# A change to a kernel

A Trainium2 kernel in Tile. Each change is traced through the code before it is run; then its result is given, and at the end why.

## The reference

~~~python
import numpy as np
import jax
import jax.numpy as jnp
def _softmax(x, axis=-1):
    return jax.nn.softmax(x, axis=axis)
def _gelu(x):
    return jax.nn.gelu(x, approximate=True)
def _silu(x):
    return jax.nn.silu(x)
def _sigmoid(x):
    return jax.nn.sigmoid(x)
def _layernorm(x, axis=-1, eps=1e-5):
    m = jnp.mean(x, axis=axis, keepdims=True)
    v = jnp.var(x, axis=axis, keepdims=True)
    return (x - m) / jnp.sqrt(v + eps)
def _scatter_add(tgt, idx, src, axis=0):
    return tgt.at[idx].add(src)
def _segment_sum(src, seg, n):
    return jax.ops.segment_sum(src, seg, n)
kernel_name = 'mk_rec_standalone_d1_rec_572006'
def setup_inputs(seed: int = 0):
    np.random.seed(seed)
    _w = jnp.asarray
    def _rec_inputs():
        import jax
        import jax.numpy as jnp
        _rk = jax.random.key(seed)
        r_x = -0.000520686 + 1.00062 * jax.random.normal(jax.random.fold_in(_rk, 1), (1024, 512), jnp.float32)
        return r_x
    r_x = _rec_inputs()
    def _L0_rec_setup():
        import jax, jax.numpy as jnp
        import numpy as np
        FEATURE_SIZE = 512
        MODEL_SIZE = 512
        EMBEDDING_SIZE = 64
        BATCH = 4096
        key = jax.random.key(seed)
        k_x, k_w, k_lw, k_lb = jax.random.split(key, 4)
        x = jax.random.normal(k_x, (BATCH, FEATURE_SIZE), dtype=jnp.float32)
        weight = jax.random.uniform(k_w, (EMBEDDING_SIZE, FEATURE_SIZE, MODEL_SIZE), dtype=jnp.float32)
        bound = 1.0 / np.sqrt(FEATURE_SIZE)
        lin_w = jax.random.uniform(k_lw, (MODEL_SIZE, FEATURE_SIZE), dtype=jnp.float32, minval=-bound, maxval=bound)
        lin_b = jax.random.uniform(k_lb, (MODEL_SIZE,), dtype=jnp.float32, minval=-bound, maxval=bound)
        return {'x': x, 'weight': weight, 'lin_w': lin_w, 'lin_b': lin_b}
    _L0_rec_all = _L0_rec_setup()
    _L0_rec_in = {k: v for k, v in _L0_rec_all.items() if k in ('weight', 'lin_w', 'lin_b', )}
    del _L0_rec_all
    return {
        "r_x": r_x,
        "L0_rec_weight": _L0_rec_in["weight"],
        "L0_rec_lin_w": _L0_rec_in["lin_w"],
        "L0_rec_lin_b": _L0_rec_in["lin_b"],
    }
def reference(r_x, L0_rec_weight, L0_rec_lin_w, L0_rec_lin_b):
    import jax
    import jax.numpy as jnp
    def _L0_rec_ref(x, weight, lin_w, lin_b):
        import jax, jax.numpy as jnp
        import numpy as np
        FEATURE_SIZE = 512
        MODEL_SIZE = 512
        EMBEDDING_SIZE = 64
        BATCH = 4096
        out_lin = x @ lin_w.T + lin_b
        xv = jnp.einsum('bf,efm->bem', x, weight)
        zp = jnp.einsum('bf,efm->bem', jnp.square(x), jnp.square(weight))
        interaction = 0.5 * jnp.sum(jnp.square(xv) - zp, axis=1)
        return out_lin + interaction
    y = _L0_rec_ref(r_x, L0_rec_weight, L0_rec_lin_w, L0_rec_lin_b)
    return y
~~~

## The kernel

This version passes the check below. Lines that stand in the diff are not repeated here, as marked.

~~~python
import heapq
from collections import defaultdict
from contextlib import ExitStack
from types import SimpleNamespace
import concourse.bass as bass
import concourse.tile as tile
from concourse import mybir
from concourse.bass import ts
from concourse._compat import with_exitstack
F32 = mybir.dt.float32
AF = mybir.ActivationFunctionType
# ... lines 12 to 22 stand in the diff
        self.ops = []
        self.writer = {}
        self.readers = defaultdict(list)
    def add(self, costs, emit, reads=(), writes=(), key=None, land=0.0, both=False):
        op = SimpleNamespace(
            n=len(self.ops), costs=costs, emit=emit, key=key, land=land,
            deps=set(), succ=[], latest=None, end=None, both=both,
        )
        for r in reads:
            if r in self.writer:
                op.deps.add(self.writer[r])
        for w in writes:
            op.deps.update(self.readers[w])
            if w in self.writer:
                op.deps.add(self.writer[w])
        for r in reads:
            self.readers[r].append(op.n)
# ... lines 40 to 45 stand in the diff
        chain = sorted((o for o in ops if o.key is not None), key=lambda o: o.key)
        t = 0.0
        for o in chain:
            o.latest = t
            t += o.costs[PE]
# ... lines 51 to 56 stand in the diff
            o = stack.pop()
# ... lines 58 to 64 stand in the diff
                if not waiting[d]:
                    stack.append(ops[d])
        left = [len(o.deps) for o in ops]
        pending = {e: set() for e in (PE, ACT, DVE, POOL, SP)}
# ... lines 69 to 80 stand in the diff
            heapq.heappush(times, free[e])
            heapq.heappush(times, running[e].end + self.HOP)
        for o in ops:
            if not left[o.n]:
# ... lines 85 to 95 stand in the diff
                o = ops[n]
                if len(o.costs) > 1 and e == DVE and o.latest + late - now > spare:
                    continue
                until = now + o.costs[e]
                if not any(
                    now + 1e-6 < at[u] < until - 0.2
                    and ops[u].latest < o.latest
                    and ops[u].latest + late < until + 0.1
                    for u in at
                ):
                    return o
            return None
        while len(done) < len(ops):
            now = heapq.heappop(times)
            moved = True
            while moved:
                moved = False
                for e in pending:
                    if free[e] > now + 1e-6:
                        continue
                    o = pick(e, now)
                    if o is None:
# ... lines 118 to 124 stand in the diff
                        over = free[POOL] - now
                        cost += 0.9 * over
                        longer(POOL, 0.35 * over)
                    elif e == POOL and free[DVE] > now + 0.1 and running[DVE].both:
                        over = free[DVE] - now
                        cost += 0.5 * over
                        longer(DVE, 0.9 * over)
                    free[e] = now + cost
                    running[e] = o
                    o.end = free[e] + o.land
                    heapq.heappush(times, free[e])
                    heapq.heappush(times, o.end + self.HOP)
                    for f in o.costs:
                        pending[f].discard(o.n)
                    done.append((o, e))
                    for x in o.succ:
                        left[x] -= 1
# ... lines 142 to 147 stand in the diff
    tc: tile.TileContext,
    xT: bass.AP,
    weight: bass.AP,
    lin_wT: bass.AP,
    lin_b: bass.AP,
# ... lines 153 to 168 stand in the diff
    )
    ps = ctx.enter_context(
        tc.tile_pool(name="ps", bufs=1, space=bass.MemoryType.PSUM)
# ... lines 172 to 394 stand in the diff
        outer_psum("b1", 0)
        product(7, b2, False)
# ... lines 397 to 409 stand in the diff
                w_squares(g, "w21")
            if i == 7:
                outer_sum(g, 3)
            if i == 4:
# ... lines 414 to 477 stand in the diff
def kernel(r_x, L0_rec_weight, L0_rec_lin_w, L0_rec_lin_b):
    import numpy as np
    import concourse.bacc as bacc
# ... lines 481 to 493 stand in the diff
    nc = bacc.Bacc("TRN2", target_bir_lowering=False, num_devices=1)
    args = [
        nc.dram_tensor(n, a.shape, F32, kind="ExternalInput").ap()
        for n, a in arrays.items()
    ]
    shape = (arrays["xT"].shape[1], arrays["lin_wT"].shape[1])
    args.append(nc.dram_tensor("out", shape, F32, kind="ExternalOutput").ap())
    with tile.TileContext(nc) as tc:
        kernel_body(tc, *args)
    r = run_bass_kernel_spmd(nc, [arrays], core_ids=[0])
    return r.results[0]["out"]
~~~

## The check

Each version is built for the chip and then run in the instruction-level simulator with its race detector on. The run must end, and the outputs must be finite and agree with the reference within bounds. A version can fail by a data race, a semaphore race, a deadlock, NaN or inf, wrong values, a read of memory that it has not written, or a refusal by the build. The simulator fills memory that was never written with NaN and refuses most reads of bytes that still belong to an earlier tile. Tile gives a tile its slot at its first write; tiles of one tag take their slots in the order in which the code first writes them, while other ready work may be reordered; a deadlock over slots is found when the kernel is built.

## Change 1, to the kernel above

~~~diff
--- before.py
+++ after.py
@@ -12,11 +12,21 @@
 ALU = mybir.AluOpType
 AX = mybir.AxisListType
 P = 128
-G = 2
+SEG = 128
 ORDER = (1, 6, 2, 7, 4, 5, 3)
+HK = (1, 6, 2, 7, 4, 3)
 SLOT = {1: 0, 7: 1, 2: 2, 4: 3, 5: 4, 6: 5, 3: 6}
 PLACE = {5: -6, 3: -2, 1: 0, 6: 3, 2: 4, 7: 6, 4: 9}
+HSLOT = {
+    19: 0, 11: 1, 12: 2, 17: 3, 2: 4, 0: 5, 10: 6, 14: 7, 7: 8, 4: 9, 16: 10, 9: 11,
+    15: 12, 5: 13, 1: 14, 18: 15, 3: 16, 8: 17, 13: 18, 6: 19,
+}
+HSEQ = (17, 10, 0, 19, 7, 4, 6, 3, 14, 16, 9, 1, 18, 11, 12, 8, 2, 15, 5, 13)
+HLEAD = 3
+AHEAD = 20.0
 PE, DVE, ACT, POOL, SP = "PE", "DVE", "ACT", "POOL", "SP"
+def groups(n_m):
+    return [16, 16] + [24] * ((n_m - 32) // 24)
 class Plan:
     HOP = 0.18
     def __init__(self):
@@ -40,6 +50,9 @@
         for w in writes:
             self.writer[w], self.readers[w] = op.n, []
         op.deps.discard(op.n)
+        op.after = max((self.ops[d].after for d in op.deps), default=-1e9)
+        if key is not None:
+            op.key = op.after = max(key, op.after + 1e-6)
         self.ops.append(op)
     def order(self, spare=4.0):
         ops = self.ops
@@ -51,6 +64,7 @@
         for o in reversed(ops):
             for d in o.deps:
                 ops[d].succ.append(o.n)
+            o.waits = [ops[d] for d in o.deps if o.key is None or ops[d].key is None]
         waiting = [len(o.succ) for o in ops]
         stack = [o for o in ops if not o.succ]
         while stack:
@@ -58,7 +72,8 @@
             latest = t if o.latest is None else o.latest
             cost = min(o.costs.values()) + o.land + self.HOP
             for x in o.succ:
-                latest = min(latest, ops[x].latest - cost)
+                if o.key is None or ops[x].key is None:
+                    latest = min(latest, ops[x].latest - cost)
             o.latest = latest
             for d in o.deps:
                 waiting[d] -= 1
@@ -69,12 +84,12 @@
         free = dict.fromkeys(pending, 0.0)
         running = dict.fromkeys(pending)
         times = [self.HOP]
-        done, late, nxt = [], 0.0, 0
+        done, late = [], 0.0
         def release(o):
             for e in o.costs:
                 pending[e].add(o.n)
         def ready(o):
-            return max([0.0] + [ops[d].end for d in o.deps]) + self.HOP
+            return max([0.0] + [d.end for d in o.waits]) + self.HOP
         def longer(e, by):
             free[e] += by
             running[e].end += by
@@ -85,11 +100,9 @@
                 release(o)
         def pick(e, now):
             if e == PE:
-                if nxt < len(chain):
-                    o = chain[nxt]
-                    if not left[o.n] and ready(o) <= now + 1e-6:
-                        return o
-                return None
+                able = [n for n in pending[e]
+                        if ops[n].latest < now - late + AHEAD and ready(ops[n]) <= now + 1e-6]
+                return ops[min(able, key=lambda n: ops[n].key)] if able else None
             at = {n: ready(ops[n]) for n in pending[e]}
             for n in sorted((n for n in at if at[n] <= now + 1e-6),
                             key=lambda n: (ops[n].latest, n)):
@@ -118,7 +131,6 @@
                         continue
                     moved = True
                     if e == PE:
-                        nxt += 1
                         late = max(late, now - o.latest)
                     cost = o.costs[e]
                     if e == DVE and o.both and free[POOL] > now + 0.1:
@@ -142,6 +154,23 @@
                         if not left[x]:
                             release(ops[x])
         return done
+class Reg:
+    def __init__(self, tile, off, n, *outer):
+        self.tile, self.off, self.n, self.outer = tile, off, n, outer
+        self.size = n
+        offs = [off]
+        for step, count in outer:
+            self.size *= count
+            offs = [o + step * k for o in offs for k in range(count)]
+        unit = tile.unit
+        self.atoms = tuple(sorted({
+            (tile.name, a) for o in offs for a in range(o // unit, (o + n - 1) // unit + 1)
+        }))
+    @property
+    def ap(self):
+        t = self.tile.ap
+        free = [list(x) for x in self.outer] + [[1, self.n]]
+        return bass.AP(tensor=t.tensor, offset=t.offset + self.off, ap=[list(t.ap[0])] + free)
 @with_exitstack
 def kernel_body(
     ctx: ExitStack,
@@ -153,16 +182,15 @@
     out: bass.AP,
 ):
     nc = tc.nc
-    NG, NQ, _, NCB, KH, N = weight.shape
     B = xT.shape[1]
+    F = xT.shape[0]
     M = out.shape[1]
-    NB = B // P
-    NK = 2 * KH
-    MG = M // NG
-    MI = MG // 4
-    E = N // MI
-    H = B // 2
-    Q = B // 4
+    E = weight.shape[0] // (F * M)
+    NB, NK, KH, N = B // P, F // P, F // P // 2, 512
+    H, Q = B // 2, B // 4
+    GROUPS = groups(M)
+    WIDE = max(GROUPS) // 2 * E
+    V = WIDE // 3
     sb = ctx.enter_context(tc.tile_pool(name="sb", bufs=1))
     dram = ctx.enter_context(
         tc.tile_pool(name="dram", bufs=1, space=bass.MemoryType.DRAM)
@@ -172,223 +200,269 @@
     )
     ctx.enter_context(tc.manual_schedule())
     buf = {}
-    def make(name, shape, pool=sb):
-        buf[name] = pool.tile(shape, F32, tag=name, name=name)
+    def make(name, size, pool=sb, unit=SEG):
+        t = pool.tile([P, size], F32, tag=name, name=name)
+        buf[name] = SimpleNamespace(name=name, ap=t[:, :], unit=unit, size=size, psum=pool is ps)
         return name
-    def ring(tag, n, shape, pool=sb):
-        names = [make(f"{tag}_{i}", shape, pool) for i in range(n)]
+    def reg(name, off=0, n=None, *outer):
+        t = buf[name]
+        return Reg(t, off, t.size - off if n is None else n, *outer)
+    def ring(names):
         state = [0]
         def take():
             state[0] += 1
-            return names[(state[0] - 1) % n]
+            return names[(state[0] - 1) % len(names)]
         return take
-    half = [P, 2, N]
     for i in range(1, 8):
-        make(f"X{i}", [P, 7, Q])
+        make(f"X{i}", 20 * P if i in HK else 7 * Q)
     for q in ("w11", "w12", "w21", "w22a", "w22b", "T1", "T2"):
-        for c in range(NCB):
-            make(f"{q}.{c}", half)
-    for pos in range(4):
-        make(f"oa{pos}", half)
-        make(f"ob{pos}", half)
-    t_ring = {k: ring(f"t{k}", 2, [P, N]) for k in range(1, 5)}
-    p5_ring, p53_ring = ring("p5", 2, half), ring("p53", 3, half)
-    c_ring, wsq_ring = ring("c", 3, half), ring("wsq", 2, half)
-    make("b1", [P, G, N], ps)
-    make("b3", [P, G, N], ps)
-    b2_ring = ring("b2", 2, [P, G, N], ps)
-    acc_ring = ring("acc", 2, [P, NB, MG])
-    w2_sum = sb.tile([P, NK, M], F32, tag="w2_sum", name="w2_sum")
-    bias = sb.tile([P, M], F32, tag="bias", name="bias_sb")
+        make(q, KH * WIDE)
+    make("oa", 4 * WIDE)
+    make("ob", 4 * WIDE)
+    make("c", 4 * WIDE)
+    t_ring = ring([make(f"t{k}", 12 * V) for k in range(2)])
+    p5_ring = ring([make(f"p5_{k}", WIDE) for k in range(2)])
+    p53_ring = ring([make(f"p53_{k}", WIDE) for k in range(2)])
+    wsq_ring = ring([make(f"wsq{k}", WIDE) for k in range(2)])
+    for name in ("b1", "b3", "b2_0", "b2_1"):
+        make(name, 2 * N, ps, N)
+    b2_ring = ring(["b2_0", "b2_1"])
+    acc_ring = ring([make(f"acc{k}", NB * max(GROUPS), sb, 4) for k in range(2)])
+    make("w2_sum", NK * M, sb, 4)
+    make("bias", M)
     acc_dram = dram.tile([P, NB, M], F32, tag="accd", name="accd")
     lin_dram = dram.tile([P, NB, M], F32, tag="lind", name="lind")
     plan = Plan()
     engines = {DVE: nc.vector, POOL: nc.gpsimd}
-    PAIR = 1.72
-    def two_input(o, a, b, sub, size=1024, psum=False):
-        costs = {DVE: 0.08 + 1.06 * size / 1024}
+    MM = 0.0034 + 0.8550 / N
+    def mm_cost(n):
+        return 0.0034 + 2 * 0.42665 * n / N
+    def tt(o, a, b, sub=False, only=None):
+        psum = a.tile.psum or b.tile.psum
+        costs = {DVE: 0.08 + 1.06 * o.size / 1024}
         if not psum:
-            costs[POOL] = 0.14 + 2.19 * size / 1024
+            costs[POOL] = 0.14 + 2.19 * o.size / 1024
         def emit(e):
             f = engines[e].tensor_sub if sub else engines[e].tensor_add
-            f(o, a, b)
-        return costs, emit
-    def whole(o, a, b, sub=False, only=None, psum=False):
-        costs, emit = two_input(buf[o], buf[a], buf[b], sub, psum=psum)
-        plan.add({e: c for e, c in costs.items() if only in (None, e)}, emit, (a, b), (o,),
-                 both=not psum)
-    def act(o, i, func, reads, writes, cost=1.04):
+            f(o.ap, a.ap, b.ap)
+        plan.add({e: c for e, c in costs.items() if only in (None, e)}, emit,
+                 a.atoms + b.atoms, o.atoms, both=not psum)
+    def copy(o, i, negative=False):
         def emit(_):
-            if func is None:
-                nc.scalar.copy(o, i)
+            if negative:
+                nc.scalar.activation(o.ap, i.ap, AF.Copy, scale=-1.0)
             else:
-                nc.scalar.activation(o, i, func)
-        plan.add({ACT: cost}, emit, reads, writes)
-    def reduce(o, i, reads, writes):
-        plan.add(
-            {DVE: 1.14},
-            lambda _: nc.vector.tensor_reduce(
-                o, i.rearrange("p a (m e) -> p a m e", e=E), axis=AX.X, op=ALU.add
-            ),
-            reads, writes,
-        )
+                nc.scalar.copy(o.ap, i.ap)
+        plan.add({ACT: 0.19 + 0.00083 * o.size}, emit, i.atoms, o.atoms)
+    def square(o, i):
+        plan.add({ACT: 0.22 + 0.00083 * o.size},
+                 lambda _: nc.scalar.activation(o.ap, i.ap, AF.Square), i.atoms, o.atoms)
+    def reduce(o, i, writes):
+        def emit(_):
+            x = i.ap
+            if len(x.shape) == 3:
+                x = x.rearrange("p a (m e) -> p a m e", e=E)
+            else:
+                x = x.rearrange("p (m e) -> p m e", e=E)
+            nc.vector.tensor_reduce(o, x, axis=AX.X, op=ALU.add)
+        plan.add({DVE: 0.08 + 1.06 * i.size / 1024}, emit, i.atoms, writes)
     def dma(o, i, reads, writes, cost=2.4, land=1.5, queue=nc.sync):
         plan.add({SP: cost}, lambda _: queue.dma_start(o, i), reads, writes, land=land)
+    def dma_add(o, i, rows, reads, writes):
+        token = ("token", len(plan.ops))
+        def emit(_):
+            nc.gpsimd.dma_start(o, i, accum_op=ALU.add)
+        plan.add({POOL: 1.0}, emit, reads, (token,))
+        plan.add({SP: 2.9 * rows / 1024}, None, reads + (token,) + writes, writes, land=2.5)
+    def mm(o, x, w, start, key):
+        plan.add(
+            {PE: mm_cost(w.n) * len(o)},
+            lambda _: [
+                nc.tensor.matmul(a.ap, b.ap, w.ap, start=start, stop=True,
+                                 skip_group_check=True)
+                for a, b in zip(o, x)
+            ],
+            sum((r.atoms for r in (*x, w, *o)), ()), sum((r.atoms for r in o), ()), key=key,
+        )
     x_src = xT.rearrange("(p k) b -> p k b", k=NK)
     lw_src = lin_wT.rearrange("(p k) m -> p k m", k=NK)
-    nc.gpsimd.dma_start(bias, lin_b.partition_broadcast(P))
+    nc.gpsimd.dma_start(reg("bias").ap, lin_b.partition_broadcast(P))
+    def x_in(h, q, r=None):
+        n = (h * 2 + q) * 2
+        name, off = ("oa", n * H) if n < 6 else ("ob", (n - 6) * H)
+        return reg(name, off, KH * H) if r is None else reg(name, off + r * H, H)
     for k in range(NK):
         q, r = divmod(k, KH)
         for h in range(2):
-            name = f"oa{2 * h + q}"
-            dma(buf[name][:, r, :], x_src[:, k, ts(h, H)], (), ((name, r),),
-                1.2, 2.0, nc.sync if h == 0 else nc.scalar)
-        dma(buf[f"ob{q}"][:, r, :], lw_src[:, k, :], (), ((f"ob{q}", r),), 1.2, 2.0)
+            o = x_in(h, q, r)
+            dma(o.ap, x_src[:, k, ts(h, H)], (), o.atoms, 1.2, 2.0,
+                nc.sync if h == 0 else nc.scalar)
+        o = reg("ob", KH * H + k * M, M)
+        dma(o.ap, lw_src[:, k, :], (), o.atoms, 1.2, 2.0)
     lin_banks = ["b1", "b3", "b2_0", "b2_1"]
     for k in range(NK):
         q, r = divmod(k, KH)
         for g, bank in enumerate(lin_banks):
-            h = g // 2
-            def emit(_, k=k, q=q, r=r, g=g, h=h, bank=bank):
-                for j in range(G):
+            x = x_in(g // 2, q, r)
+            w = reg("ob", KH * H + k * M, M)
+            def emit(_, k=k, g=g, bank=bank, x=x, w=w):
+                for j in range(2):
                     nc.tensor.matmul(
-                        buf[bank][:, j, :],
-                        buf[f"oa{2 * h + q}"][:, r, ts((g * G + j) % (NB // 2), P)],
-                        buf[f"ob{q}"][:, r, :],
-                        start=(k == 0),
-                        stop=(k == NK - 1),
+                        reg(bank, j * N, N).ap, x.ap[:, ts((g * 2 + j) % (NB // 2), P)], w.ap,
+                        start=(k == 0), stop=(k == NK - 1),
                     )
-            plan.add({PE: PAIR}, emit, ((f"oa{2 * h + q}", r), (f"ob{q}", r)),
-                     (bank,), key=-1000 + 4 * k + g)
+            plan.add({PE: 2 * mm_cost(N)}, emit, x.atoms + w.atoms, reg(bank).atoms,
+                     key=-1000 + 4 * k + g)
     for g, bank in enumerate(lin_banks):
-        o = ("ob2", "ob3", "c_0", "c_1")[g]
-        for j in range(G):
-            costs, emit = two_input(buf[o][:, j, :], buf[bank][:, j, :], bias, False, 512, True)
-            plan.add(costs, emit, (bank,), ((o, j),))
-        dma(lin_dram[:, ts(g, G), :], buf[o], ((o, 0), (o, 1)), (o,))
-    def block4(i):
-        return buf[f"X{i}"][:, 0:4, :].rearrange("p (k q) b -> p k (q b)", k=2)
-    a_buf = {"A11": "oa0", "A12": "oa1", "A21": "oa2", "A22": "oa3"}
-    def a_parts(*names):
-        return tuple((a_buf[n], r) for n in names if n in a_buf for r in range(KH)) + tuple(
-            n for n in names if n not in a_buf
+        name, off = ("c", g * 2 * M) if g < 3 else ("w22b", 0)
+        for j in range(2):
+            tt(reg(name, off + j * M, M), reg(bank, j * N, N), reg("bias"))
+        o = reg(name, off, 2 * M)
+        dma(lin_dram[:, ts(g, 2), :].rearrange("p a m -> p (a m)"), o.ap, o.atoms, (("lin", g),))
+    def x_block(i):
+        return reg(f"X{i}", 0, 4 * Q)
+    for i, a in ((1, (0, 0)), (2, (0, 1)), (4, (1, 1))):
+        copy(x_block(i), x_in(*a))
+    def minus_both(o, a, b):
+        plan.add(
+            {DVE: 0.08 + 1.06 * o.size / 1024},
+            lambda _: nc.vector.scalar_tensor_tensor(
+                o.ap, a.ap, -1.0, b.ap, ALU.mult, ALU.subtract
+            ),
+            a.atoms + b.atoms, o.atoms, both=True,
         )
-    def a_ap(n):
-        return buf[a_buf[n]] if n in a_buf else block4(int(n[1]))
-    for i, n in ((1, "A11"), (2, "A12"), (4, "A22")):
-        act(block4(i), a_ap(n), None, a_parts(n), (f"X{i}",))
-    for i, a, b, sub in ((5, "A21", "A22", 0), (6, "X5", "A11", 1), (7, "A11", "A21", 1), (3, "A12", "X6", 1)):
-        costs, emit = two_input(block4(i), a_ap(a), a_ap(b), sub)
-        plan.add(costs, emit, a_parts(a, b), (f"X{i}",), both=True)
+    tt(x_block(5), x_in(1, 1), x_in(1, 0), True)
+    minus_both(x_block(6), x_block(5), x_in(0, 0))
+    tt(x_block(7), x_in(0, 0), x_in(1, 0), True)
+    minus_both(x_block(3), x_in(0, 1), x_block(6))
     for i in ORDER:
-        x = buf[f"X{i}"]
-        a11, a21, a12, a22 = (x[:, s, :] for s in range(4))
-        s1, s2, s4 = (x[:, s, :] for s in range(4, 7))
+        a11, a21, a12, a22, s1, s2, s4 = (reg(f"X{i}", s * Q, Q) for s in range(7))
         for o, a, b, sub in ((s1, a21, a22, 0), (s2, s1, a11, 1), (s4, a12, s2, 1), (a21, a11, a21, 1)):
-            costs, emit = two_input(o, a, b, sub, 256)
-            plan.add(costs, emit, (f"X{i}",), (f"X{i}",), both=True)
-    for n in a_buf.values():
-        plan.add({SP: 0.0}, None, (), (n,) + tuple((n, r) for r in range(KH)))
-    for n in ("ob0", "ob1", "ob2", "ob3", "c_0", "c_1"):
-        plan.add({SP: 0.0}, None, (), (n, (n, 0), (n, 1)))
+            tt(o, a, b, sub)
+    def widen(i):
+        def x(slot, *outer):
+            return reg(f"X{i}", slot * P, P, *outer)
+        def pair(slot):
+            return x(slot, (P, 2))
+        def both(slot):
+            return x(slot, (0, 2))
+        tt(pair(2), pair(0), pair(2), True)
+        tt(pair(8), both(3), pair(5), True)
+        tt(pair(10), pair(1), both(3), True)
+        tt(pair(12), pair(5), pair(1), True)
+        tt(pair(14), both(7), pair(5), True)
+        tt(x(7), x(7), x(3), True)
+        minus_both(x(16), x(0), x(5))
+        tt(x(17), x(4), x(5))
+        tt(x(18), x(0), x(4), True)
+        tt(x(19), x(0), x(6), True)
+        tt(x(4), x(6), x(4), True)
+        tt(x(1), x(0), x(1))
+        tt(x(2), x(2), x(0), True)
     QUAD = ("w11", "w12", "w21", "w22")
     def w(g, q):
         return q + "ab"[g % 2] if q == "w22" else q
-    def load(g):
-        for q in (0, 1, 3, 2):
-            for c in range(NCB):
-                n = f"{w(g, QUAD[q])}.{c}"
-                dma(buf[n], weight[g, q][:, c], (), (n,))
+    base = [0]
+    for mg in GROUPS:
+        base.append(base[-1] + mg)
+    def source(g, q):
+        iw = GROUPS[g] // 2 * E
+        lo = base[g] * F * E + q * P * KH * iw
+        return weight[lo:lo + P * KH * iw].rearrange("(p x) -> p x", p=P)
+    def load(g, names):
+        iw = GROUPS[g] // 2 * E
+        for name, q in names:
+            for k in range(KH):
+                o = reg(name, k * iw, iw)
+                dma(o.ap, source(g, q)[:, k * iw:(k + 1) * iw], (), o.atoms, 2.4 * iw / 1024)
     def outer_sum(g, which):
-        o, a, b = {
-            1: ("T1", "w12", "w11"),
-            2: ("T2", w(g, "w22"), "T1"),
-            3: ("w12", w(g, "w22"), "w12"),
-            4: ("w21", "w21", "T2"),
+        o, i = {
+            1: ("T1", None), 2: ("T2", "T1"), 3: ("w12", w(g, "w22")), 4: ("w21", "T2"),
         }[which]
-        for c in range(NCB):
-            whole(f"{o}.{c}", f"{a}.{c}", f"{b}.{c}", True, DVE)
+        n = KH * GROUPS[g] // 2 * E
+        o = reg(o, 0, n)
+        if i is None:
+            dma_add(o.ap, source(g, 0), n, (), o.atoms)
+        else:
+            dma_add(o.ap, reg(i, 0, n).ap, n, reg(i, 0, n).atoms, o.atoms)
     def w_squares(g, q):
         row, col = divmod(QUAD.index(q), 2)
-        for c in range(NCB):
-            n, sq = f"{w(g, q)}.{c}", wsq_ring()
-            act(buf[sq], buf[n], AF.Square, (n,), (sq,), 1.07)
-            m = g * MG + (2 * col + c) * MI
-            reduce(w2_sum[:, ts(row, KH), m:m + MI], buf[sq], (sq,), (("w2", row, m),))
-    def finish(g, i, n, pos):
-        row, col = {2: (0, 0), 3: (0, 1), 4: (1, 0), 5: (1, 1)}[i]
-        q, cc = divmod(pos, 2)
-        b, m = (row * 2 + q) * G, (col * 2 + cc) * MI
-        act(buf[n], buf[n], AF.Square, (n,), (n,), 1.07)
-        reduce(buf[acc_name[g]][:, b:b + G, m:m + MI], buf[n], (n,), ((acc_name[g], i, pos),))
+        mi = GROUPS[g] // 2
+        for k in range(KH):
+            i, sq = reg(w(g, q), k * mi * E, mi * E), reg(wsq_ring(), 0, mi * E)
+            square(sq, i)
+            o = reg("w2_sum", (row * KH + k) * M + base[g] + col * mi, mi)
+            reduce(o.ap, sq, o.atoms)
+    def finish(g, i, r, row, m):
+        half, col = {2: (0, 0), 3: (0, 1), 4: (1, 0), 5: (1, 1)}[i]
+        mg = GROUPS[g]
+        n = r.n // E
+        o = reg(acc_name[g], (half * 4 + row) * mg + col * mg // 2 + m, n,
+                *(((mg, r.outer[0][1]),) if r.outer else ()))
+        square(r, r)
+        reduce(o.ap, r, o.atoms)
     ADDEND = {6: "oa", 2: "oa", 7: "ob", 4: "oa", 3: "ob"}
-    TARGET = {1: "oa", 6: "ob", 2: "oa", 7: "oa", 3: "ob"}
+    TARGET = {1: "oa", 6: "ob", 2: "oa", 7: "oa", 3: "ob", 4: "c"}
     RHS = {1: "w11", 2: "w21", 3: "w22", 4: "w21", 5: "T1", 6: "T2", 7: "w12"}
     acc_name = {}
-    acc_parts = [(i, pos) for i in (2, 3, 4, 5) for pos in range(4)]
-    def tree(s, g, i):
-        r = [f"{w(g, RHS[i])}.{c}" for c in range(NCB)]
-        b11, b21, b12, b22 = (buf[r[c]][:, k, :] for c in range(NCB) for k in range(KH))
-        t = {k: t_ring[k]() for k in range(1, 5)}
-        for k, a, b, reads in (
-            (1, b12, b11, (r[0], r[1])),
-            (2, b22, buf[t[1]], (r[1], t[1])),
-            (3, b22, b12, (r[1],)),
-            (4, b21, buf[t[2]], (r[0], t[2])),
-        ):
-            costs, emit = two_input(buf[t[k]], a, b, True, 512)
-            plan.add({POOL: costs[POOL]}, emit, reads, (t[k],))
-        rhs = {
-            1: (b11, r[0]), 2: (b21, r[0]), 3: (b22, r[1]), 4: (buf[t[4]], t[4]),
-            5: (buf[t[1]], t[1]), 6: (buf[t[2]], t[2]), 7: (buf[t[3]], t[3]),
-        }
-        def product(p, b, first):
-            op, name = rhs[p]
-            def emit(_):
-                for j in range(G):
-                    nc.tensor.matmul(
-                        buf[b][:, j, :], buf[f"X{i}"][:, SLOT[p], ts(j, P)], op,
-                        start=first, stop=True, skip_group_check=True,
-                    )
-            plan.add({PE: PAIR}, emit, (name, f"X{i}", b), (b,), key=7 * s + PLACE[p])
-        def copy(o, b):
-            act(buf[o], buf[b], None, (b,), (o,))
-        def target(pos):
-            return f"{TARGET[i]}{pos}" if i in TARGET else c_ring()
-        def outer_psum(b, pos):
+    def tree(time, g, i):
+        iw = GROUPS[g] // 2 * E
+        n = iw // 2
+        r = w(g, RHS[i])
+        b11, b12, b21, b22 = (reg(r, k * iw + c * n, n) for k in range(KH) for c in range(2))
+        tn = t_ring()
+        t = {k: reg(tn, (k - 1) * n, n) for k in range(1, 5)}
+        for o, a, b in ((t[1], b12, b11), (t[2], b22, t[1]), (t[3], b22, b12), (t[4], b21, t[2])):
+            tt(o, a, b, True, POOL)
+        rhs = {1: b11, 2: b21, 3: b22, 4: t[4], 5: t[1], 6: t[2], 7: t[3]}
+        pair = 2 * mm_cost(n)
+        def product(p, bank, first):
+            mm([reg(bank, j * N, n) for j in range(2)],
+               [reg(f"X{i}", SLOT[p] * Q + j * P, P) for j in range(2)],
+               rhs[p], first, time + PLACE[p] * pair)
+        def whole(bank):
+            return reg(bank, 0, n, (N, 2))
+        def part(name, pos):
+            q, cc = divmod(pos, 2)
+            return reg(name, 2 * q * WIDE + cc * n, n, (WIDE, 2))
+        def small(name):
+            return reg(name, 0, n, (n, 2))
+        def end(name, pos):
+            q, cc = divmod(pos, 2)
+            finish(g, i, part(name, pos), 2 * q, cc * n // E)
+        def outer_psum(bank, pos):
             if i == 1:
-                copy(f"oa{pos}", b)
+                copy(part("oa", pos), whole(bank))
             elif i == 5:
-                for n in (f"oa{pos}", f"ob{pos}"):
-                    whole(n, n, b, psum=True)
-                finish(g, i, f"oa{pos}", pos)
+                for o in ("oa", "ob"):
+                    tt(part(o, pos), part(o, pos), whole(bank))
+                end("oa", pos)
             else:
-                o = target(pos)
-                whole(o, b, f"{ADDEND[i]}{pos}", psum=True)
+                tt(part(TARGET[i], pos), whole(bank), part(ADDEND[i], pos))
                 if i in (2, 4, 3):
-                    finish(g, i, o, pos)
-        def outer_sbuf(b, p, pos):
+                    end(TARGET[i], pos)
+        def outer_sbuf(bank, p, pos):
             if i == 1:
-                whole(f"oa{pos}", b, p, psum=True)
+                tt(part("oa", pos), whole(bank), small(p))
             elif i == 5:
-                whole(p, b, p, psum=True)
-                for n in (f"oa{pos}", f"ob{pos}"):
-                    whole(n, n, p)
-                finish(g, i, f"oa{pos}", pos)
+                tt(small(p), whole(bank), small(p))
+                for o in ("oa", "ob"):
+                    tt(part(o, pos), part(o, pos), small(p))
+                end("oa", pos)
             else:
-                a, o = f"{ADDEND[i]}{pos}", target(pos)
-                z = p if o == a else o
-                whole(z, b, p, psum=True)
-                whole(o, z, a)
+                a, o = part(ADDEND[i], pos), part(TARGET[i], pos)
+                z = small(p) if TARGET[i] == ADDEND[i] else o
+                tt(z, whole(bank), small(p))
+                tt(o, z, a)
                 if i in (2, 4, 3):
-                    finish(g, i, o, pos)
+                    end(TARGET[i], pos)
         b2, p5, p53 = b2_ring(), p5_ring(), p53_ring()
         product(5, "b3", True)
-        copy(p5, "b3")
+        copy(small(p5), whole("b3"))
         product(3, "b3", False)
-        copy(p53, "b3")
+        copy(small(p53), whole("b3"))
         product(1, "b1", True)
-        copy(b2, "b1")
+        copy(whole(b2), whole("b1"))
         product(6, b2, False)
         outer_sbuf(b2, p53, 1)
         product(2, "b1", False)
@@ -397,13 +471,132 @@
         outer_sbuf(b2, p5, 3)
         product(4, b2, False)
         outer_psum(b2, 2)
-    for g in range(NG):
+        return 14 * mm_cost(n)
+    def wide_tree(time, g, i, fresh_bank):
+        iw = GROUPS[g] // 2 * E
+        r = w(g, RHS[i])
+        def bk(k, c):
+            return reg(r, k * iw + (2 - c) * V, V)
+        def cols(k):
+            return reg(r, k * iw, V, (2 * V, 2))
+        def twice(x):
+            return Reg(x.tile, x.off, x.n, (0, 2))
+        tn = t_ring()
+        def t(k, count=1):
+            return reg(tn, k * V, V, *(((V, 2),) if count == 2 else ()))
+        sums = (
+            (t(9), bk(0, 1), bk(1, 1), 0),
+            (t(0, 2), cols(0), twice(bk(0, 1)), 1),
+            (t(2, 2), t(0, 2), twice(bk(1, 1)), 1),
+            (t(4, 2), t(2, 2), cols(1), 0),
+            (t(11), bk(1, 0), bk(1, 2), 0),
+            (t(8), t(11), bk(1, 1), 1),
+            (t(6, 2), t(0, 2), twice(t(8)), 0),
+            (t(10), t(6), bk(0, 0), 0),
+        )
+        for o, a, b, sub in sums:
+            tt(o, a, b, sub, POOL)
+        rhs = {
+            0: t(4), 10: t(5), 17: t(9), 19: t(10), 7: t(2), 16: bk(0, 2), 15: t(0),
+            1: bk(1, 2), 4: t(3), 9: bk(0, 0), 5: t(1), 18: bk(1, 0), 14: bk(1, 1),
+            3: t(6), 8: bk(1, 0), 13: t(8), 6: t(7), 2: bk(1, 2), 11: bk(0, 0), 12: bk(0, 2),
+        }
+        fresh, main = fresh_bank, b2_ring()
+        aux = "b2_1" if main == "b2_0" else "b2_0"
+        bank = {"T": (fresh, 0), "U": (fresh, 1), "Q": (main, 0), "S": (main, 1),
+                "R": (aux, 0), "V": (aux, 1)}
+        cost = mm_cost(V)
+        def h(b, half=None):
+            name, k = bank[b]
+            return reg(name, k * N, 2 * V) if half is None else reg(name, k * N + half * V, V)
+        def product(p, b, half, first=False):
+            mm([h(b, half)], [reg(f"X{i}", HSLOT[p] * P, P)], rhs[p], first,
+               time + (HSEQ.index(p) - HLEAD) * cost)
+        def cell(name, m, c):
+            return reg(name, m * WIDE + (2 - c) * V, V)
+        def cells(name, m, c, m2, c2):
+            x, y = cell(name, m, c), cell(name, m2, c2)
+            return reg(name, x.off, V, (y.off - x.off, 2))
+        pn, qn = p5_ring(), p53_ring()
+        pp, p19, n5 = reg(pn, 0, 2 * V), reg(pn, 2 * V, V), reg(qn, 0, V)
+        if i == 5:
+            outs = (("oa", "oa"), ("ob", "ob"))
+        else:
+            outs = ((TARGET[i], ADDEND.get(i)),)
+        def leave(b, half, at, extra=None, sub=False, extra_sub=False):
+            x = h(b, half)
+            for o, a in outs:
+                f = cell if len(at) == 2 else cells
+                d = f(o, *at)
+                if a is None:
+                    if extra is not None:
+                        tt(d, x, extra, extra_sub)
+                    else:
+                        copy(d, x, sub)
+                elif extra is None:
+                    tt(d, f(a, *at), x, sub)
+                else:
+                    tt(d, f(a, *at), extra, extra_sub)
+                    tt(d, d, x, sub)
+        product(17, "U", 0, True)
+        copy(Reg(h("Q").tile, h("Q").off, V, (V, 2)), twice(h("U", 0)))
+        product(10, "T", 1, True)
+        product(0, "T", 0)
+        copy(h("S"), h("T"))
+        copy(pp, h("T"))
+        product(19, "U", 1)
+        copy(p19, h("U", 1))
+        product(7, "Q", 0)
+        product(4, "Q", 1)
+        copy(h("R"), h("Q"))
+        product(6, "S", 1)
+        product(3, "S", 0)
+        tt(h("S", 1), h("S", 1), p19, True)
+        copy(h("V"), h("S"), True)
+        product(14, "U", 0)
+        leave("U", 0, (3, 1))
+        product(16, "Q", 0)
+        product(9, "Q", 1)
+        leave("Q", None, (1, 2, 2, 0), pp)
+        product(1, "R", 0)
+        product(18, "R", 1)
+        leave("R", None, (3, 2, 3, 0), pp)
+        product(11, "V", 0)
+        product(12, "V", 1)
+        if ADDEND.get(i) is None and i != 5:
+            leave("V", 0, (1, 0), p19, extra_sub=True)
+            leave("V", 1, (2, 2))
+        else:
+            for o, a in outs:
+                at = (1, 0, 2, 2)
+                if o == a:
+                    tt(cell(o, 1, 0), cell(o, 1, 0), p19, True)
+                tt(cells(o, *at), cells(a, *at), h("V"))
+                if o != a:
+                    tt(cell(o, 1, 0), cell(o, 1, 0), p19, True)
+        product(8, "S", 0)
+        product(2, "S", 1)
+        copy(n5, h("S", 1))
+        leave("S", 0, (0, 0), p19)
+        leave("S", 1, (0, 2), sub=True)
+        product(15, "Q", 0)
+        product(5, "Q", 1)
+        leave("Q", None, (1, 1, 2, 1))
+        product(13, "S", 0)
+        leave("S", 0, (0, 1), n5, extra_sub=True)
+        if i in (2, 4, 5, 3):
+            for m in (3, 1, 2, 0):
+                finish(g, i, reg(outs[0][0], m * WIDE, iw), m, 0)
+        return 20 * cost
+    time, fresh = 0.0, "b1"
+    for g, mg in enumerate(GROUPS):
         acc_name[g] = acc_ring()
-        load(g)
+        load(g, (("w11", 0), ("w12", 1), ("T1", 1), ("T2", 3)))
         outer_sum(g, 1)
         outer_sum(g, 2)
+        load(g, ((w(g, "w22"), 3), ("w21", 2)))
         w_squares(g, "w12")
-        for idx, i in enumerate(ORDER):
+        for i in ORDER:
             if i == 1:
                 w_squares(g, "w11")
             if i == 2:
@@ -414,64 +607,73 @@
                 outer_sum(g, 4)
             if i == 5:
                 w_squares(g, "w22")
-            tree(7 * g + idx, g, i)
-        if g + 1 < NG:
-            names = tuple((acc_name[g], *k) for k in acc_parts)
-            dma(acc_dram[:, :, ts(g, MG)], buf[acc_name[g]], names, names + (("accd", g),))
-    xe = {(h, q): (f"w11.{q}", f"w12.{q}")[h] for h in range(2) for q in range(2)}
-    last = acc_name[NG - 1]
-    edge = M - MG
-    acc_all = ("T2.0", "T2.1", w(NG, "w22") + ".0", w(NG, "w22") + ".1")
-    lin_all = ("w21.0", "w21.1", "T1.0", "T1.1")
-    for (h, q), n in xe.items():
-        dma(buf[n], x_src[:, ts(q, KH), ts(h, H)], (), (n,))
-    for g in range(NB // G):
-        n, a = lin_all[g], acc_all[g]
-        dma(buf[a][:, :, 0:edge], acc_dram[:, ts(g, G), 0:edge],
-            tuple(("accd", x) for x in range(NG - 1)), (a,))
-        dma(buf[n], lin_dram[:, ts(g, G), :], (), (n,))
-    for n in xe.values():
+            hk = i in HK and mg == max(GROUPS)
+            if hk and GROUPS[g - 1] != mg:
+                widen(i)
+            if hk:
+                fresh = "b1" if fresh == "b3" else "b3"
+                time += wide_tree(time, g, i, fresh)
+            else:
+                fresh = "b1"
+                time += tree(time, g, i)
+        if g + 1 < len(GROUPS):
+            o = reg(acc_name[g], 0, NB * mg)
+            dma(acc_dram[:, :, base[g]:base[g + 1]], o.ap.rearrange("p (b m) -> p b m", b=NB),
+                o.atoms, (("accd", g),), 1.0)
+    last = len(GROUPS) - 1
+    edge, mg = base[last], GROUPS[last]
+    def area(name):
+        return reg(name, 0, 2 * N)
+    xe = {(0, 0): area("w11"), (0, 1): area("X1"), (1, 0): area("T2"), (1, 1): area("X6")}
+    acc_all = [area(n) for n in (w(last + 1, "w22"), "X2", "w12", "X7")]
+    lin_all = [area(n) for n in ("w21", "X4", "T1", "X5")]
+    def view(r, lo=0, hi=M):
+        return r.ap.rearrange("p (a m) -> p a m", a=2)[:, :, lo:hi]
+    for (h, q), x in xe.items():
+        dma(view(x), x_src[:, ts(q, KH), ts(h, H)], (), x.atoms)
         plan.add(
             {DVE: 1.24},
-            lambda _, x=buf[n]: nc.vector.scalar_tensor_tensor(
-                x, x, -0.5, x, ALU.mult, ALU.mult
+            lambda _, x=x: nc.vector.scalar_tensor_tensor(
+                x.ap, x.ap, -0.5, x.ap, ALU.mult, ALU.mult
             ),
-            (n,), (n,),
+            x.atoms, x.atoms,
         )
+    for g in range(4):
+        dma(view(acc_all[g], 0, edge), acc_dram[:, ts(g, 2), 0:edge],
+            tuple(("accd", k) for k in range(last)), acc_all[g].atoms)
+        dma(view(lin_all[g]), lin_dram[:, ts(g, 2), :], (("lin", g),), lin_all[g].atoms)
     def add_acc(g, lo, hi, a, reads):
-        l = buf[lin_all[g]][:, :, lo:hi]
+        r = lin_all[g]
         plan.add(
-            {DVE: 0.15 + 1.09 * (hi - lo) / N},
-            lambda _: nc.vector.scalar_tensor_tensor(l, a, 0.5, l, ALU.mult, ALU.add),
-            reads + (lin_all[g],), (lin_all[g],),
+            {DVE: 0.15 + 1.09 * 2 * (hi - lo) / 1024},
+            lambda _: nc.vector.scalar_tensor_tensor(
+                view(r, lo, hi), a, 0.5, view(r, lo, hi), ALU.mult, ALU.add
+            ),
+            reads + r.atoms, r.atoms,
         )
-    for g in range(NB // G):
-        add_acc(g, 0, edge, buf[acc_all[g]][:, :, 0:edge], (acc_all[g],))
-    for g in range(NB // G):
-        rows = {0: (2, 3), 1: (4, 5)}[g // 2]
-        reads = tuple((last, i, 2 * (g % 2) + c) for i in rows for c in range(2))
-        add_acc(g, edge, M, buf[last][:, ts(g, G), :], reads)
+    for g in range(4):
+        add_acc(g, 0, edge, view(acc_all[g], 0, edge), acc_all[g].atoms)
+    for g in range(4):
+        r = reg(acc_name[last], g * 2 * mg, 2 * mg)
+        add_acc(g, edge, M, r.ap.rearrange("p (a m) -> p a m", a=2), r.atoms)
     out_dst = out.rearrange("(n p) m -> p n m", p=P)
-    w2_parts = tuple(("w2", row, m * MI) for row in range(2) for m in range(M // MI))
     for g, bank in enumerate(("b3", "b1", "b2_0", "b2_1")):
-        o = acc_all[g]
         h = g // 2
-        for j in range(G):
+        for j in range(2):
             def emit(_, bank=bank, g=g, h=h, j=j):
                 for k in range(NK):
                     nc.tensor.matmul(
-                        buf[bank][:, j, :],
-                        buf[xe[h, k // KH]][:, k % KH, ts((g * G + j) % (NB // 2), P)],
-                        w2_sum[:, k, :],
+                        reg(bank, j * N, N).ap,
+                        view(xe[h, k // KH])[:, k % KH, ts((g * 2 + j) % (NB // 2), P)],
+                        reg("w2_sum", k * M, M).ap,
                         start=(k == 0), stop=(k == NK - 1),
                     )
-            plan.add({PE: 2 * PAIR}, emit, (xe[h, 0], xe[h, 1]) + w2_parts,
-                     ((bank, j),) + ((bank,) if j == 0 else ()), key=1e6 + 2 * g + j)
-            costs, emit = two_input(
-                buf[o][:, j, :], buf[bank][:, j, :], buf[lin_all[g]][:, j, :], False, 512, True
-            )
-            plan.add(costs, emit, ((bank, j), lin_all[g], o), ((o, "out", j),))
-            dma(out_dst[:, g * G + j, :], buf[o][:, j, :], ((o, "out", j),), ())
+            plan.add({PE: 4 * mm_cost(N)}, emit,
+                     xe[h, 0].atoms + xe[h, 1].atoms + reg("w2_sum").atoms,
+                     reg(bank, j * N, N).atoms, key=1e6 + 2 * g + j)
+            o = Reg(acc_all[g].tile, j * M, M)
+            tt(o, reg(bank, j * N, N), Reg(lin_all[g].tile, j * M, M))
+            dma(out_dst[:, g * 2 + j, :], o.ap, o.atoms, ())
     for op, engine in plan.order():
         if op.emit:
             op.emit(engine)
@@ -481,13 +683,15 @@
     from concourse.bass_utils import run_bass_kernel_spmd
     w = np.asarray(L0_rec_weight)
     n_e, n_f, n_m = w.shape
-    p, n_k, width = 128, n_f // 128, 512
-    m_in = width // n_e
-    groups = n_m // (4 * m_in)
-    w = w.reshape(n_e, p, 2, n_k // 2, groups, 2, 2, m_in).transpose(4, 2, 5, 1, 6, 3, 7, 0)
+    p, n_k = 128, n_f // 128
+    parts, m0 = [], 0
+    for mg in groups(n_m):
+        part = w[:, :, m0:m0 + mg].reshape(n_e, p, 2, n_k // 2, 2, mg // 2)
+        parts.append(part.transpose(2, 4, 1, 3, 5, 0).reshape(-1))
+        m0 += mg
     arrays = {
         "xT": np.ascontiguousarray(np.asarray(r_x).T),
-        "weight": np.ascontiguousarray(w).reshape(groups, 4, p, 2, n_k // 2, width),
+        "weight": np.concatenate(parts),
         "lin_wT": np.ascontiguousarray(np.asarray(L0_rec_lin_w).T),
         "lin_b": np.ascontiguousarray(L0_rec_lin_b),
     }
~~~

### Trace

1. Hunks in order. Constants: `SEG`, `HK`, `HSLOT`, `HSEQ`, `groups`. `Plan.add`/`order`: `after`, `waits`, and a PE picker that takes the lowest key among able products. `Reg`: an access pattern plus atoms of `unit` elements. Allocation: flat tiles, `make(name, size)`. Helpers: `tt`, `copy`, `square`, `reduce`, `dma`, `dma_add`, `mm`. Start-up: x and lin_w staged in `oa`/`ob`, linear result in `c`/`w22b`, new signs for X3, X5, X6. `widen` fills slots of 128 columns. `load`/`outer_sum`: T1, T2, w12, w21 now built by accumulating DMAs. `tree` on flat regions; new `wide_tree`; group loop; tail; host packing of the weights into one flat array.

2. Space. `groups(512)` is 16, 16 and twenty times 24, in all 512. E = 64, so WIDE = 12·64 = 768 and V = 256. Floats per partition: X is 6·2560 + 1792 = 17152; seven weight tiles of 1536 make 10752; `oa`, `ob`, `c` make 9216; t makes 6144; p5, p53 and wsq make 4608; acc 384; w2_sum 2048; bias 512. The sum is 50816 floats, 203264 bytes, against about 212992 usable. PSUM holds four tiles of 1024 floats, exactly eight banks. Both fit.

3. Do the staging regions overlap? `x_in` gives n = 0, 2, 4 in `oa` at 0, 1024, 2048, and n = 6 in `ob` at 0. lin_w takes `ob` from 1024 to 3072. The linear results take `c` at 0, 1024, 2048 and 1024 floats of `w22b`. All lie inside their tiles and are disjoint.

4. Are the new signs right? X5 = A22 − A21, X6 = −X5 − A11, X7 = A11 − A21, X3 = −A12 − X6. The weights become T1 = B12 + B11, T2 = B22 + T1, w12 = B12 + B22, w21 = B21 + T2. Put B' = (−B11, B12; B21, −B22) and A' = (−A11, A12; −A21, A22). The old scheme on A' and B' has T1' = T1, T2' = −T2, T3' = −w12, T4' = w21, S1' = X5, S2' = −X6, S3' = −X7, S4' = −X3. Every product equals X_i times its new operand, since the negatives pair up. The result differs from the old one only in the sign of whole output columns, and each value is squared in `finish`. The algebra holds, provided the sums are really formed.

5. Are they formed? `load(g, (("w11", 0), ("w12", 1), ("T1", 1), ("T2", 3)))` places B12 in T1 through `dma(..., (), o.atoms, ...)`. Then `outer_sum(g, 1)` runs `dma_add(o.ap, source(g, 0), n, (), o.atoms)`, so here `reads` is `()` and `writes` is T1's atoms.

6. Inside `dma_add` there are two ops. The first is `plan.add({POOL: 1.0}, emit, reads, (token,))`, and it alone carries the `nc.gpsimd.dma_start(o, i, accum_op=ALU.add)`. The second is `plan.add({SP: ...}, None, reads + (token,) + writes, writes, land=2.5)`, with no emit. Which of them depends on the load of T1? `add` collects `self.writer[r]` for reads, and readers and writers of `writes`. For the first op reads is empty and writes is a fresh token, `("token", len(plan.ops))`, without writer or reader. Its `deps` is the empty set. Only the silent second op waits for T1's load.

7. Could something else hold the first op back? `left[o.n]` is 0, so `release(o)` puts it in `pending[POOL]` before the loop. `ready` gives max([0.0]) + HOP = 0.18, and `times` starts at `[self.HOP]`, so at now = 0.18 it is able. In `pick` the `spare` test applies to `e == DVE` only, and the `any(...)` test needs a pending POOL op with a later ready time. At that moment the other dependency-free POOL ops are the same kind of emit for groups 1 to 21, all at 0.18. The engine order is PE, ACT, DVE, POOL, SP, so SP has not yet taken even the first x load. The X sums wait for staged x. One of these accumulates is therefore chosen at 0.18.

8. Middle trip: POOL is free again about 1.2 us later. The earliest SP work is a queue of x and lin_w loads at cost 1.2 each, followed by weight loads, so POOL goes on through further dependency-free accumulates while it has nothing more urgent. Any T1 load of group 0 can be taken by SP only when `pick(SP)` runs, after POOL's first choice at the same tick.

9. Does plan order decide real order? The final loop is `for op, engine in plan.order(): if op.emit: op.emit(engine)`, and `tc.manual_schedule()` is entered. The instructions are thus traced in `done` order. Automatic dependencies derive from that order: the accumulating DMA comes first, and the load of T1 becomes a later writer that is made to wait for it. Synchronisation makes this wrong order firm and does not turn it round.

10. What does that instruction touch? The Trainium skill, in the DMA page, says that an accumulate reads its destination and writes it later. T1's only writers in the code are `load` and `outer_sum(g, 1)`; start-up staging uses `oa`, `ob`, `c` and `w22b`, never T1. So the first accumulate reads bytes of T1 that no instruction has written. The simulator has NaN there. Were the run to go on, NaN would stand in T1 until the load overwrote it, leaving T1 = B12 without B11, and T2, w21 and products 5, 6 and 4 would be wrong.

11. The same helper for the others: `outer_sum(g, 2)` reads T1's atoms, so it waits for the silent op of sum 1, yet nothing ties its emit to T2's load or w12's for sum 3. For sum 3 the emit also ignores the `square` that reads w12. These add order faults of the same kind, but they come later.

12. Remaining places, briefly. The accumulate is issued from GpSimd, which the skill's DMA page requires, and both sides are fp32, so it is legal there. `tt` withholds POOL whenever an input is in PSUM; the PSUM-writing `tt(h("S", 1), h("S", 1), p19, True)` has a PSUM input, so it stays on DVE with one PSUM input. `minus_both` reads SBUF only. `t_ring` in `tree` needs 4·384 of 3072 floats. `widen` runs when g = 2, since `GROUPS[1]` is 16, before the first `wide_tree` of each X. The wide bilinear scheme itself was not expanded term by term; the verdict does not need it.

13. Weighing. Space, signs and staging close. The fault in `dma_add` is certain: the first planned POOL instruction adds into T1 before any write of T1. It is met at the very start, ahead of any wrong sum in the output. The forecast is a failure by reading never-written memory; the NaN it yields, or wrong values after the overwrite, are the other forms it could be reported in.

Verdict before the run: it reads memory that it has not written, or goes out of bounds (chance of passing: 4 in 100).

### Result

The version read memory that it had not written, or went out of bounds.

~~~text
RuntimeError: Attempt to read data for sbuf tensor T1_77 (id: 18) accessed memory that's uninitialized
~~~

## Trying a fix

Step 6 of the trace found this fault, and step 10 the unwritten bytes: the message's T1_77 is the tile T1, likely with a suffix added by the build. The emitting op must itself wait for the target's writers and, because of w12, its readers.

~~~diff
--- before.py
+++ after.py
@@ -273,5 +273,5 @@
         def emit(_):
             nc.gpsimd.dma_start(o, i, accum_op=ALU.add)
-        plan.add({POOL: 1.0}, emit, reads, (token,))
+        plan.add({POOL: 1.0}, emit, reads + writes, (token,) + writes)
         plan.add({SP: 2.9 * rows / 1024}, None, reads + (token,) + writes, writes, land=2.5)
     def mm(o, x, w, start, key):
~~~

Each accumulating DMA now follows the loads of its target, the sums before it and the squares that read w12, so the traced order matches the order of the code. The silent op still models landing. No tile or space is added, and every new edge points backwards, so no cycle arises. The remaining risk is a second fault in the wide scheme, whose terms the trace did not expand, or in the changed plan order. Chance of passing: 88 in 100.

The patched version passed the check.

The run confirms the cause: with the target's atoms on the emitting op, the whole check passes, wide scheme included, though the patched version was not run on a chip. The patch cures the fault and keeps the accumulating DMAs; it gives up only the freedom to issue one before its target is ready. The wait for readers matters for `outer_sum(g, 4)` too: it writes w21, which has earlier readers. "the sums before it" and "the traced order matches the order of the code" hold only between ops that dependencies on atoms tie, directly or through other ops: sum 3 touches neither T1 nor T2 and need not follow sums 1 and 2, and the planner may still reorder ops that no such dependencies tie. In `Plan.add` an atom in `writes` already waits for its last writer and its readers, so the `+ writes` among the reads adds no edge; the atoms in `writes` are what cure the fault. No other printed place needs mending.

## Why change 1 failed

The rule comes from the code: `Plan.add` builds dependencies only from the atoms in `reads` and `writes`, and only an op with an `emit` issues an instruction. Before the change `outer_sum` went through `whole`, whose single op both emitted and carried the operands and the target.

The result would be wrong on a chip too. The accumulate would add to stale bytes and the later load would overwrite the sum, leaving T1 without B11; that outcome is not run.

The trace in hindsight. The forecast of the failure was right. Steps 5 to 7 decided it.

Step 8 is false in "POOL is free again about 1.2 us later": the cost is 1.0 with nothing running on DVE, so POOL is free at 1.18. Step 10 is false in "T1's only writers in the code are `load` and `outer_sum(g, 1)`": the tail also writes T1 through `lin_all` (a DMA, then `add_acc`), but after the groups, so the finding stands.

Step 11's further order faults are real in the code. The patched version lacks them, since the same line now carries those atoms. The wide scheme that step 12 left unexpanded passed with the repair.

To carry over. When a hand-written planner splits one transfer into an issuing op and a silent timing op, check that the op which emits itself waits for the earlier writers and readers of the destination. In this planner the destination in `writes` is enough for that; where a write does not wait for earlier writers, an accumulating DMA needs it among the reads too, since it reads its destination.
